# A change to a kernel

A Trainium2 kernel in raw Bass. Each change is traced through the code before it is run; then its result is given, and at the end why.

## The inputs

From the reference program:

~~~python
kernel_name = 'mk_cond_resid_d2_seqx_r8_a81c6f'
~~~

The reference program's inputs, by name, type and shape:

~~~text
x: float32 [128, 32, 128]
cond_8: float32 [128, 8]
L0_cond_skill_gate: float32 [8, 128, 512]
L0_cond_skill_up: float32 [8, 128, 512]
L0_cond_skill_down: float32 [8, 512, 128]
L0_cond_shared_gate: float32 [128, 512]
L0_cond_shared_up: float32 [128, 512]
L0_cond_shared_down: float32 [512, 128]
L1_cond_W_base: float32 [128, 128]
L1_cond_b_base: float32 [128]
L1_cond_As: float32 [8, 16, 128]
L1_cond_Bs: float32 [8, 128, 16]
~~~

## The kernel

This version passes the check below. Parts that the changes do not touch are left out, as marked.

~~~python
from contextlib import ExitStack
import numpy as np
import concourse.bass as bass
from concourse import mybir
P = 128
B, S, H, I = 128, 32, 128, 512
E, K = 8, 2
R, LORA_SCALE = 16, 2.0
NUM_MOE_LAYERS = 12
T = 16
N = T * S
TILES = B // T
HALF = E - 1
RT, RH, RN = 16, 8, 9
# ... lines 15 to 18 left out
END = NINE + RN
SLOTS = END + END % 2
W = RT * S
NB = I // P
FIRST = 3
SH = FIRST + UNITS
# ... lines 25 to 27 left out
GU = 2 * I
WC = GU + NB * H
NC = 3
WARM = 10
MARK = 5
# ... lines 33 to 56 left out
def moe_lora_kernel(nc, xT, cond, condT, skill_w, shared_w, lora_w, bias, const, outT):
    f32, f32r = mybir.dt.float32, mybir.dt.float32r
    i32, u32 = mybir.dt.int32, mybir.dt.uint32
    ALU, ACT, AX = mybir.AluOpType, mybir.ActivationFunctionType, mybir.AxisListType
    ENG = mybir.EngineType
    ds = bass.ds
    with ExitStack() as ctx:
        def sb(name, shape, dt=f32):
            return ctx.enter_context(nc.sbuf_tensor(name, shape, dt))
        def bank(name):
            return ctx.enter_context(nc.psum_tensor(name, [P, N], f32))
        def sem(name):
            return ctx.enter_context(nc.semaphore(name))
        acc = sb("acc", [P, B * S])
        x_hl = sb("x_hl", [P, 2, B * S], f32r)
# ... lines 72 to 75 left out
        sh_hi = sb("sh_hi", [P, WC], f32r)
        sh_lo = sb("sh_lo", [P, WC], f32r)
# ... lines 78 to 80 left out
        a_hi = [sb(f"a_hi{j}", [P, N], f32r) for j in range(NB)]
        a_lo = [sb(f"a_lo{j}", [P, N], f32r) for j in range(NB)]
# ... lines 83 to 92 left out
        pair, out_sb = ([w[:, i * N:(i + 1) * N] for i in range(3)] for w in w_raw)
        PAIRS, OUTS = len(pair), len(out_sb)
        const_sb = sb("const_sb", [P, C_END])
        logits = sb("logits", [P, E])
# ... lines 97 to 103 stand in the diff
        top_f = sb("top_f", [P, K])
        hot = sb("hot", [P, K, E])
        chosen = sb("chosen", [P, E])
        topsum = sb("topsum", [P, 2])
        wn = sb("wn", [P, 3, K])
        w_rep = sb("w_rep", [P, 2, K, P], f32r)
# ... lines 110 to 113 left out
        counts = sb("counts", [P, E])
        largest = sb("largest", [P, 1])
        big = sb("big", [P, E])
        first_rows = sb("first_rows", [P, E])
        put_nine = sb("put_nine", [P, E])
        odd = sb("odd", [P, E])
        before = sb("before", [P, 2, E, E])
# ... lines 121 to 133 left out
        w_slot = sb("w_slot", [P, SLOTS])
        expert_i = sb("expert_i", [1, 32], i32)
        slot_i = sb("slot_i", [1, SLOTS], i32)
        pos_i = sb("pos_i", [1, B, K], i32)
        G = [bank("G0"), bank("G1")]
        U = [bank("U0"), bank("U1")]
# ... lines 140 to 149 stand in the diff
        lora_in, bias_in, cond_er_in = sem("lora_in"), sem("bias_in"), sem("cond_er_in")
        raw_in = [sem("raw0_in"), sem("raw1_in")]
        negmax_ready, exp_done = sem("negmax_ready"), sem("exp_done")
# ... lines 153 to 159 stand in the diff
        whi_done, gate_up_lo_done = sem("whi_done"), sem("gate_up_lo_done")
        full_down_lo_done, half_down_lo_done = sem("full_down_lo_done"), sem("half_down_lo_done")
        full_gathered, half_gathered = sem("full_gathered"), sem("half_gathered")
        gate_done, up_done, down_done = sem("gate_done"), sem("up_done"), sem("down_done")
        gelu_done, mul_done = sem("gelu_done"), sem("mul_done")
        ahi_done, alo_done = sem("ahi_done"), sem("alo_done")
        y_done = sem("y_done")
        pair_done, pairs_added = sem("pair_done"), sem("pairs_added")
        zhi_done, zlo_done = sem("zhi_done"), sem("zlo_done")
        h_done, hw_done = sem("h_done"), sem("hw_done")
        hhi_done, hlo_done = sem("hhi_done"), sem("hlo_done")
        o_done, out_ready = sem("o_done"), sem("out_ready")
        stored = [sem(f"stored{i}") for i in range(OUTS)]
        dve_step = sem("dve_step")
        warm_ready, pos_ready = sem("warm_ready"), sem("pos_ready")
# ... lines 175 to 204 left out
        def first_slot(v, kind):
            if kind == "h":
                return half(v - FIRST) * RH + FULL * RT
            if kind == "m":
                return (v - FIRST - 1) * RH
# ... lines 210 to 220 stand in the diff
            sp.dma_start(acc[:, 0:N], xT[:, 0:N]).then_inc(x0_in, 16)
            sp.dma_start(const_sb[:, 0:C_EARLY], const[:, 0:C_EARLY]).then_inc(const_in, 16)
            load_shared(1)
            load_shared(2)
            for t in range(1, TILES):
                sp.dma_start(acc[:, t * N:(t + 1) * N], xT[:, t * N:(t + 1) * N]).then_inc(x_in[t - 1], 16)
            sp.dma_start(const_sb[:, C_EARLY:], const[:, C_EARLY:]).then_inc(const_rest_in, 16)
            def fetch(v, par, before=None):
                e = sp.value_load(expert_i[0:1, ds(v - FIRST, 1)], min_val=0, max_val=E - 1)
                if before == "h":
                    sp.wait_ge(half_down_lo_done, number(v - 2, before))
                elif before is not None:
                    sp.wait_ge(full_down_lo_done, number(v - 2, before))
                sp.dma_start(w_raw[par][:], skill_w[ds(e, 1)].rearrange("e p c -> p (e c)")
                             ).then_inc(raw_in[par], 16)
            sp.wait_ge(expert_ready, 1)
            fetch(FIRST, 0)
            sp.wait_ge(sh_hi_done, NC)
            for k in range(NC):
                sp.wait_ge(sh_lo_done[k], 1)
# ... lines 241 to 254 left out
            for t in range(TILES - 1):
                sp.wait_ge(out_ready, t + 1)
                sp.dma_start(outT[:, t * N:(t + 1) * N], out_sb[t % OUTS]).then_inc(stored[t % OUTS], 16)
            t = TILES - 1
            for part in range(2):
                c = halves_of[part]
                sp.wait_ge(out_ready, t + 1 + part)
                sp.dma_start(outT[:, t * N:(t + 1) * N][:, c], out_sb[t % OUTS][:, c]).then_inc(stored[t % OUTS], 16)
            for i in range(OUTS):
                sp.wait_ge(stored[i], 16 * (len(range(i, TILES, OUTS)) + (i == t % OUTS)))
        @block.tensor
        def _(pe):
            def product(out, lhs, rhs, start, stop):
                pe.matmul(out, lhs[0], rhs[0], start=start, stop=False)
                pe.matmul(out, lhs[0], rhs[1], start=False, stop=False)
                return pe.matmul(out, lhs[1], rhs[0], start=False, stop=stop)
            def down(v, par, kind, ring, j, w):
                if j == 0:
                    if not (isinstance(v, int) and v < 2):
# ... lines 274 to 283 stand in the diff
                    b = blocks * j + i
                    c = slice(GU + b * H, GU + (b + 1) * H)
                    a = (ring + j) % NB
                    last = product(D[par][:, 0:n], (w[0][:, c], w[1][:, c]),
                                   (a_hi[a][:, i * n:(i + 1) * n], a_lo[a][:, i * n:(i + 1) * n]),
# ... lines 289 to 303 stand in the diff
                if this != "s":
                    r = v - FIRST
                    x = xg_half if this == "h" else xg[buf]
                    rhs = (x[:, 0, 0:n], x[:, 1, 0:n])
                    pe.wait_ge(half_gathered if this == "h" else full_gathered, number(v, this))
                else:
# ... lines 310 to 343 stand in the diff
                        if k == j:
                            f(*args)
            lora = [(lora_hi[:, k * P:(k + 1) * P], lora_lo[:, k * P:(k + 1) * P]) for k in range(3)]
            def lora_in_products(t):
# ... lines 348 to 351 left out
                product(HB[:], lora[0], z, True, True).then_inc(h_done, 1)
# ... lines 353 to 355 left out
            def lora_out_product(t):
                pe.wait_ge(hlo_done, t + 1)
                product(OB[:], lora[2], (h_hi[:], h_lo[:]), False, True).then_inc(o_done, 1)
            pe.wait_ge(warm_ready, 1)
            for _ in range(WARM):
                pe.matmul(OB[:, 0:P], g[3][:, 0:P], g[3][:, 0:P], start=True, stop=True)
            def count_products():
                pe.wait_ge(const_in, 16)
                pe.wait_ge(chosen_ready, 1)
                pe.matmul(HB[:, 0:E], const_sb[:, C_TRI:C_ONE], chosen[:], start=True, stop=True)
                pe.matmul(HB[:, E:2 * E], const_sb[:, C_ONE:C_STEP], chosen[:], start=True, stop=True
                          ).then_inc(counts_done, 1)
            def table_products():
                pe.wait_ge(slots_ready, 1)
                pe.wait_ge(rep_ready, 1)
                for k in range(K):
                    for part in range(2):
                        pe.matmul(OB[:, 0:SLOTS], w_rep[:, part, k, :], at_slot[:, k, :],
                                  start=k + part == 0, stop=k + part == K)
                for k in range(K):
                    pe.matmul(HB[:, 0:SLOTS], b_rep[:], at_slot[:, k, :], start=k == 0, stop=k == K - 1)
                for k in range(K):
# ... lines 378 to 390 stand in the diff
                unit(v + 1, 0, "h", "m", 2)
                unit(v + 2, 1, "m", "h", 0, buf=1)
                unit(v + 3, 0, "h", "m", 0)
            unit(LATE - 1, 1, "m", "h", 2, buf=0)
# ... lines 395 to 410 left out
            for part, p in enumerate(halves_of):
                pe.wait_ge(alo_done, first_step(SH + 4, "s") + NB + part)
                last = product(D[1][:, p], (sh_hi[:, c], sh_lo[:, c]), (a_hi[1][:, p], a_lo[1][:, p]),
                               False, part == 1)
            last.then_inc(down_done, 1)
            lora_out_product(6)
            z_last = acc[:, cols(7)]
            for part, p in enumerate(halves_of):
                pe.wait_ge(y_done, ALL + part)
                pe.matmul(G[part][:, p], lora_raw[:, 0:P], z_last[:, p], start=True, stop=True).then_inc(h_done, 1)
            for part, p in enumerate(halves_of):
                pe.matmul(U[part][:, p], lora_raw[:, P:2 * P], z_last[:, p], start=True, stop=False)
                pe.wait_ge(hw_done, 8 + part)
                pe.matmul(U[part][:, p], lora_raw[:, 2 * P:3 * P], h_last[:, p], start=False, stop=True
                          ).then_inc(o_done, 1)
# ... lines 426 to 445 stand in the diff
                c = slice(k * CH, (k + 1) * CH)
                act.activation(w_hi[par][:, c], w_raw[par][:, c], ACT.Copy).then_inc(whi_done, 1)
# ... lines 448 to 455 stand in the diff
                    first = isinstance(v, int) and q < 2
                    act.wait_ge(gate_done, q + 1)
                    if not (isinstance(v, int) and q < NB):
                        act.wait_ge(alo_done, q - NB + 1)
                    w = width(this)
                    act.activation(g[(ring + j) % NB][:, 0:w], G[j % 2][:, 0:w], ACT.Gelu_apprx_tanh
                                   ).then_inc(gelu_done, 1)
                    if not (early or j == caught_up):
                        high_part(q - 1, (ring + j - 1) % NB, w if j else width(before))
                    for k, on, chunk in splits(this) if nxt else ():
                        if k == j:
                            split_weights(v + on, (par + on) % 2, chunk)
                    for k, f, args in between:
                        if k == j:
# ... lines 470 to 475 stand in the diff
                    act.wait_ge(y_done, t + UNITS + 1)
                if t > 1:
                    act.wait_ge(h_done, t - 1)
                    act.wait_ge(o_done, t - 1)
                act.activation(z_hi[t % 2][:], acc[:, cols(t)], ACT.Copy).then_inc(zhi_done, 1)
            def split_h(t):
# ... lines 482 to 484 left out
                act.activation(h_hi[:], HB[:], ACT.Copy).then_inc(hhi_done, 1)
# ... lines 486 to 490 left out
                               ).then_inc(out_ready, 1)
            def tables():
                act.wait_ge(tables_done, 1)
                act.activation(slot_i[:], HB[0:1, 0:SLOTS], ACT.Copy, scale=float(S))
# ... lines 495 to 503 stand in the diff
                unit(v + 1, 0, "h", ring=2, nxt=True)
                unit(v + 2, 1, "m", ring=0, nxt=True)
                unit(v + 3, 0, "h", ring=0, nxt=True)
            unit(LATE - 1, 1, "m", nxt=True)
# ... lines 508 to 511 left out
            def split_lora():
                act.wait_ge(lora_ready, 1)
                act.activation(lora_hi[:], lora_raw[:], ACT.Copy).then_inc(lora_hi_done, 1)
# ... lines 515 to 521 left out
            last = first_step(SH + 4, "s")
# ... lines 523 to 539 left out
            for part, p in enumerate(halves_of):
                act.wait_ge(mul_done, last + NB + part)
                act.activation(a_hi[1][:, p], g[1][:, p], ACT.Copy).then_inc(ahi_done, 1)
            output(6, OB)
            act.wait_ge(stored[7 % OUTS], 16 * (7 // OUTS))
            for part, p in enumerate(halves_of):
                act.wait_ge(o_done, 8 + part)
# ... lines 547 to 549 left out
        def _(dve):
            count = [0]
            def step(instruction):
                count[0] += 1
                instruction.then_inc(dve_step, 1)
                return count[0]
            def seen(n):
                dve.wait_ge(dve_step, n)
            dve.memset(g[3][:], 1.0).then_inc(warm_ready, 1)
# ... lines 559 to 574 stand in the diff
                dve.tensor_tensor(sh_lo[:, c], w_raw[1][:, c], sh_hi[:, c].bitcast(f32), ALU.subtract
                                  ).then_inc(sh_lo_done[k], 1)
            def split_x(t, done):
                dve.wait_ge(x_hi_done, t + 1)
# ... lines 579 to 630 stand in the diff
            def number_fulls():
                seen(count[0])
                seen(step(dve.tensor_tensor(
                    before[:, 1], tri, fulls[:].unsqueeze(1).to_broadcast([P, E, E]), ALU.mult)))
# ... lines 635 to 637 left out
            def compare_units():
# ... lines 639 to 649 left out
            def name_experts():
                seen(count[0])
                seen(step(dve.tensor_tensor(
                    past[:, 0:UNITS - 1, E - 1:], own[:, 0:UNITS - 1],
                    owner[0:1, :].unsqueeze(1).to_broadcast((1, UNITS - 1, E)), ALU.mult)))
# ... lines 655 to 660 stand in the diff
                seen(step(dve.tensor_tensor(moved[:], in_half[:], apart, ALU.mult)))
                seen(step(dve.tensor_tensor(place, at_full, moved[:], ALU.add)))
                seen(step(dve.tensor_tensor(place, place, put_nine[:], ALU.add)))
# ... lines 664 to 673 stand in the diff
                dve.tensor_tensor(w_lo[par][:, c], w_raw[par][:, c], w_hi[par][:, c].bitcast(f32),
                                  ALU.subtract).then_inc(full_down_lo_done if k == 2 else gate_up_lo_done, 1)
# ... lines 676 to 682 stand in the diff
                early = isinstance(v, int) and v < FIRST
                for j in range(steps_of(this)):
                    q = first_step(v, this) + j
                    a = (ring + j) % NB
# ... lines 687 to 693 stand in the diff
                    for k, f, args in between:
                        if k == j:
                            f(*args)
                    if early:
                        low_part(q, a)
            def finish_routed(v, par, kind):
                m, slot = rows(kind), first_slot(v, kind)
                dve.wait_ge(down_done, v + 1)
                dve.tensor_tensor(y[:, ds(slot * S, m * S)].rearrange("p (b s) -> p b s", s=S),
                                  D[par][:, 0:m * S].rearrange("p (b s) -> p b s", s=S),
                                  w_slot[:, ds(slot, m)].unsqueeze(2).to_broadcast([P, m, S]),
                                  ALU.mult).then_inc(y_done, 1)
            def finish_shared(v, par, t, added=0):
# ... lines 707 to 709 left out
                dve.tensor_tensor(acc[:, cols(t)], D[par][:], acc[:, cols(t)], ALU.add).then_inc(y_done, 1)
            def add_pairs(t, finished=0):
# ... lines 712 to 714 left out
                dve.tensor_tensor(acc[:, cols(t)], acc[:, cols(t)], pair[t % PAIRS], ALU.add).then_inc(pairs_added, 1)
# ... lines 716 to 719 left out
            def weigh_h(t, h_bank, out):
                dve.wait_ge(h_done, t + 1)
                dve.tensor_tensor(out.rearrange("p (b s) -> p b s", s=S),
                                  h_bank[:].rearrange("p (b s) -> p b s", s=S),
                                  cond_er[:, ds(t * T, T)].unsqueeze(2).to_broadcast([P, T, S]),
                                  ALU.mult).then_inc(hw_done, 1)
            def split_h(t):
                dve.wait_ge(hhi_done, t + 1)
                dve.tensor_tensor(h_lo[:], HB[:], h_hi[:].bitcast(f32), ALU.subtract).then_inc(hlo_done, 1)
            def split_steps(v, par, this, nxt):
                return [(k, split_weights, (v + on, (par + on) % 2, chunk))
                        for k, on, chunk in splits(this) if not (nxt == "h" and on == 1 and chunk == 2)]
            def mixed(v, ring, nxt="h"):
                unit(v, 1, "m", ring, split_steps(v, 1, "m", nxt) + [(3, finish_routed, (v - 1, 0, "h"))])
            def half_unit(v, ring):
# ... lines 735 to 750 stand in the diff
                mixed(v + 2, 0)
                half_unit(v + 3, 0)
            mixed(LATE - 1, 2, "f")
# ... lines 754 to 762 left out
            def scale_cond():
                dve.wait_ge(cond_er_in, 16 * R)
                dve.tensor_scalar(cond_er[:], cond_er[:], LORA_SCALE, None, ALU.mult).then_inc(dve_step, 1)
# ... lines 766 to 784 left out
            last = first_step(SH + 4, "s")
# ... lines 786 to 808 left out
            for part, p in enumerate(halves_of):
                dve.wait_ge(ahi_done, last + NB + part)
                dve.tensor_tensor(a_lo[1][:, p], g[1][:, p], a_hi[1][:, p].bitcast(f32), ALU.subtract
                                  ).then_inc(alo_done, 1)
# ... lines 813 to 815 left out
            for p in halves_of:
                dve.tensor_tensor(z_last[:, p], D[1][:, p], z_last[:, p], ALU.add).then_inc(y_done, 1)
            for part, p in enumerate(halves_of):
                rows_of = cond_er[:, ds(7 * T + part * T // 2, T // 2)].unsqueeze(2).to_broadcast([P, T // 2, S])
                dve.wait_ge(h_done, 8 + part)
# ... lines 821 to 824 left out
        def _(pool):
            pool.wait_ge(const_in, 16)
            pool.tensor_copy(b_rep[:], const_sb[:, C_B:C_B + 1].to_broadcast([P, P]))
            def split_shared(k):
                c = slice(k * CH, (k + 1) * CH)
                pool.wait_ge(sh_hi_done, k + 1)
                pool.tensor_tensor(sh_lo[:, c], w_raw[1][:, c], sh_hi[:, c].bitcast(f32), ALU.subtract
# ... lines 832 to 842 stand in the diff
                pool.tensor_tensor(x_hl[:, 1, c], acc[:, c], x_hl[:, 0, c].bitcast(f32), ALU.subtract
                                   ).then_inc(x_lo_done, 1)
            def mark_slots():
                pool.wait_ge(const_rest_in, 16)
                pool.tensor_copy(ident[:], const_sb[:, C_ID:C_END])
                pool.wait_ge(pos_ready, 1)
# ... lines 849 to 855 stand in the diff
                split_x(t)
            pool.wait_ge(tables_ready, 1)
            pool.wait_ge(x0_lo_done, 1)
            pool.wait_ge(x_lo_done, TILES - 1)
            def gather(v, kind, buf=None, after=None, its="m"):
                if after is not None:
                    its = "h" if kind == "h" else its
                    pool.wait_ge(up_done, first_step(after, its) + steps_of(its))
# ... lines 864 to 868 left out
                for i in range(rows(kind)):
                    last = pool.tensor_copy(x[:, :, i * S:(i + 1) * S], x_hl[:, :, ds(row[i], S)])
                last.then_inc(half_gathered if kind == "h" else full_gathered, 1)
            def split_down(v):
                c = slice(2 * CH, 3 * CH)
                pool.wait_ge(whi_done, NC * (v - FIRST) + NC)
# ... lines 875 to 899 left out
            def add_rows(t):
                flat = pos_i[:].rearrange("p b k -> p (b k)")
                for h in range(2):
# ... lines 903 to 910 left out
                    for i in range(T // 2):
                        c = (h * T // 2 + i) * S
                        last = pool.tensor_tensor(pair[t % PAIRS][:, c:c + S], y[:, ds(at[2 * i], S)],
# ... lines 914 to 918 left out
def kernel(**inputs):
# ... lines 920 to 922 left out
    cond = np.asarray(inputs["cond_8"])
    def packed(gate, up, down):
# ... lines 925 to 927 left out
        both = np.concatenate([gate, up], axis=-2).reshape(*lead, H, GU)
        down = np.moveaxis(down.reshape(*lead, NB, P, H), -3, -2).reshape(*lead, P, NB * H)
# ... lines 930 to 951 left out
~~~

## The check

Each version is built for the chip and then run in the instruction-level simulator with its race detector on. The run must end, and the outputs must be finite and agree with the reference within bounds. A version can fail by a data race, a semaphore race, a deadlock, NaN or inf, wrong values, a read of memory that it has not written, or a refusal by the build. The simulator fills memory that was never written with NaN and refuses most reads of bytes that still belong to an earlier tile.

## Change 1, to the kernel above

~~~diff
--- before.py
+++ after.py
@@ -97,7 +97,7 @@
         negmax = sb("negmax", [P, 2])
         expd = sb("expd", [P, E])
         expsum = sb("expsum", [P, 2])
-        gelu_unused = sb("gelu_unused", [P, 1])
+        unused = sb("unused", [P, 2])
         probs = sb("probs", [P, E])
         top = sb("top", [P, 8])
         top_i = sb("top_i", [P, 8], u32)
@@ -140,10 +140,11 @@
         D = [bank("D0"), bank("D1")]
         HB, OB = bank("HB"), bank("OB")
         POS = N - 3 * E * E
-        small = [D[0][:, k * E:(k + 1) * E] for k in range(E)]
+        small = [HB[:, (k + 2) * E:(k + 3) * E] for k in range(E)]
         ceil_count, odd_before, past_rest, start_again, at_full, apart, place, owner = small
-        tri = D[0][:, E * E:2 * E * E].rearrange("p (e f) -> p e f", f=E)
-        numbers, by_size, rank, length, to_nine = (D[0][:, (2 * E + k) * E:(2 * E + k + 1) * E] for k in range(5))
+        tri = HB[:, (2 + E) * E:(2 + 2 * E) * E].rearrange("p (e f) -> p e f", f=E)
+        numbers, by_size, rank, length, to_nine = (
+            HB[:, (2 + 2 * E + k) * E:(3 + 2 * E + k) * E] for k in range(5))
         cond_in, const_in, const_rest_in = sem("cond_in"), sem("const_in"), sem("const_rest_in")
         x0_in, shared_in = sem("x0_in"), [sem(f"shared{k}_in") for k in range(NC)]
         x_in = [sem(f"x{t}_in") for t in range(1, TILES)]
@@ -153,7 +154,7 @@
         chosen_ready, counts_done = sem("chosen_ready"), sem("counts_done")
         weights_ready, w_rep_done, rep_ready = sem("weights_ready"), sem("w_rep_done"), sem("rep_ready")
         expert_ready, slots_ready = sem("expert_ready"), sem("slots_ready")
-        tables_done, tables_ready = sem("tables_done"), sem("tables_ready")
+        tables_done, tables_ready, w_slot_ready = sem("tables_done"), sem("tables_ready"), sem("w_slot_ready")
         sh_hi_done, sh_lo_done = sem("sh_hi_done"), [sem(f"sh_lo{k}_done") for k in range(NC)]
         x_hi_done, x0_lo_done, x_lo_done = sem("x_hi_done"), sem("x0_lo_done"), sem("x_lo_done")
         lora_ready, lora_hi_done, lora_split = sem("lora_ready"), sem("lora_hi_done"), sem("lora_split")
@@ -210,11 +211,12 @@
             if kind == "n":
                 return NINE
             return (v - LATE + HALF) * RT
+        def early_u(q):
+            return (U[0], U[1], OB)[q % 3] if q < NB + 2 else U[q % 2]
         def half(r):
             return r // 2 if isinstance(r, int) else r >> 1
         @block.sync
         def _(sp):
-            sp.dma_start(logits[:], cond).then_inc(cond_in, 16)
             def load_shared(k):
                 c = slice(k * CH, (k + 1) * CH)
                 sp.dma_start(w_raw[1][:, c], shared_w[:, c]).then_inc(shared_in[k], 16)
@@ -274,10 +276,6 @@
                         pe.wait_ge(y_done, v - 1)
                     if kind != "s":
                         pe.wait_ge(half_down_lo_done if kind == "h" else full_down_lo_done, number(v, kind))
-                    elif isinstance(v, int) and v == 0:
-                        pe.wait_ge(sh_lo_done[2], 1)
-                    elif isinstance(v, int) and v == 1:
-                        pe.wait_ge(slots_ready, 1)
                 pe.wait_ge(alo_done, first_step(v, kind) + j + 1)
                 blocks, n = NB // steps_of(kind), rows(kind) * S
                 for i in range(blocks):
@@ -289,15 +287,47 @@
                                    start=b == 0, stop=b == NB - 1)
                 if b == NB - 1:
                     last.then_inc(down_done, 1)
-            def first_product(w, rhs):
+            def first_unit(count_products):
+                x_hi, x_lo = x_hl[:, 0, 0:N], x_hl[:, 1, 0:N]
+                def part(bank, w, c, x, start=False, stop=False):
+                    return pe.matmul(bank[:], w[:, c:c + P], x, start=start, stop=stop)
+                pe.wait_ge(sh_hi_done, 1)
                 pe.wait_ge(x_hi_done, 1)
-                pe.wait_ge(sh_hi_done, 1)
-                pe.matmul(G[0][:], w[0][:, 0:P], rhs[0], start=True, stop=False)
+                part(G[0], sh_hi, 0, x_hi, start=True)
+                part(U[0], sh_hi, P, x_hi, start=True)
+                pe.wait_ge(sh_lo_done[0], 1)
+                part(G[0], sh_lo, 0, x_hi)
+                part(U[0], sh_lo, P, x_hi)
                 pe.wait_ge(x0_lo_done, 1)
-                pe.matmul(G[0][:], w[0][:, 0:P], rhs[1], start=False, stop=False)
-                pe.wait_ge(sh_lo_done[0], 1)
-                pe.matmul(G[0][:], w[1][:, 0:P], rhs[0], start=False, stop=True).then_inc(gate_done, 1)
-            def unit(v, par, this, before, ring, t=None, buf=None, after_step=(), after_gate=None):
+                part(G[0], sh_hi, 0, x_lo, stop=True).then_inc(gate_done, 1)
+                part(U[0], sh_hi, P, x_lo, stop=True).then_inc(up_done, 1)
+                product(G[1][:], (sh_hi[:, 2 * P:3 * P], sh_lo[:, 2 * P:3 * P]), (x_hi, x_lo), True, True
+                        ).then_inc(gate_done, 1)
+                product(U[1][:], (sh_hi[:, 3 * P:4 * P], sh_lo[:, 3 * P:4 * P]), (x_hi, x_lo), True, True
+                        ).then_inc(up_done, 1)
+                count_products()
+                pe.wait_ge(sh_hi_done, 2)
+                pe.wait_ge(gelu_done, 1)
+                part(G[0], sh_hi, 4 * P, x_hi, start=True)
+                part(G[0], sh_hi, 4 * P, x_lo)
+                part(OB, sh_hi, 5 * P, x_hi, start=True)
+                part(OB, sh_hi, 5 * P, x_lo)
+                pe.wait_ge(sh_lo_done[1], 1)
+                part(G[0], sh_lo, 4 * P, x_hi, stop=True).then_inc(gate_done, 1)
+                part(OB, sh_lo, 5 * P, x_hi, stop=True).then_inc(up_done, 1)
+                pe.wait_ge(sh_hi_done, 3)
+                pe.wait_ge(alo_done, 1)
+                part(D[1], sh_hi, GU, a_hi[0][:], start=True)
+                part(D[1], sh_hi, GU, a_lo[0][:])
+                pe.wait_ge(gelu_done, 2)
+                product(G[1][:], (sh_hi[:, 6 * P:7 * P], sh_lo[:, 6 * P:7 * P]), (x_hi, x_lo), True, True
+                        ).then_inc(gate_done, 1)
+                product(U[0][:], (sh_hi[:, 7 * P:8 * P], sh_lo[:, 7 * P:8 * P]), (x_hi, x_lo), True, True
+                        ).then_inc(up_done, 1)
+                pe.wait_ge(sh_lo_done[2], 1)
+                part(D[1], sh_lo, GU, a_hi[0][:])
+                down(0, 1, "s", 0, 1, (sh_hi, sh_lo))
+            def unit(v, par, this, before, ring, t=None, buf=None, after_step=()):
                 w = (sh_hi, sh_lo) if this == "s" else (w_hi[par], w_lo[par])
                 w_before = (sh_hi, sh_lo) if before == "s" else (w_hi[1 - par], w_lo[1 - par])
                 blocks, n = NB // steps_of(this), rows(this) * S
@@ -310,34 +340,28 @@
                     rhs = tuple(x_hl[:, k, ds(t * N, N)] for k in range(2))
                 for j in range(steps_of(this)):
                     q = first_step(v, this) + j
-                    first = isinstance(v, int) and q < 2
                     if blocks * j % 2 == 0 and this != "s":
                         pe.wait_ge(gate_up_lo_done, 2 * r + 1 + blocks * j // 2)
-                    if j == 2 and isinstance(v, int) and v == 0:
-                        pe.wait_ge(sh_lo_done[1], 1)
-                    if not first:
-                        pe.wait_ge(gelu_done, q - 1)
-                    if isinstance(v, int) and q == 0:
-                        first_product(w, rhs)
-                    for i in range(blocks if not (isinstance(v, int) and q == 0) else 0):
+                    pe.wait_ge(gelu_done, q - 1)
+                    for i in range(blocks):
                         c = 2 * (blocks * j + i) * P
                         last = product(G[j % 2][:, i * n:(i + 1) * n], (w[0][:, c:c + P], w[1][:, c:c + P]),
                                        rhs, True, True)
-                    if not (isinstance(v, int) and q == 0):
-                        last.then_inc(gate_done, 1)
-                    if after_gate is not None and j == 0:
-                        after_gate()
-                    if not first:
-                        early = isinstance(v, int) and q < NB * FIRST + 2
-                        pe.wait_ge(alo_done if early else mul_done, q - 1)
+                    last.then_inc(gate_done, 1)
+                    early = isinstance(v, int) and v < FIRST
+                    u_bank = early_u(q) if early else U[j % 2]
+                    if isinstance(v, int) and q < NB * FIRST + 2:
+                        pe.wait_ge(alo_done, q - 2 if q < 2 * NB else q - 1)
+                    else:
+                        pe.wait_ge(mul_done, q - 1)
                     for i in range(blocks):
                         c = 2 * (blocks * j + i) * P + P
-                        last = product(U[j % 2][:, i * n:(i + 1) * n], (w[0][:, c:c + P], w[1][:, c:c + P]),
+                        last = product(u_bank[:, i * n:(i + 1) * n], (w[0][:, c:c + P], w[1][:, c:c + P]),
                                        rhs, True, True)
                     last.then_inc(up_done, 1)
                     if j >= 2:
                         down(v, par, this, ring, j - 2, w)
-                    elif before is not None:
+                    else:
                         k = steps_of(before)
                         down(v - 1, 1 - par, before, (ring - k) % NB, k - 2 + j, w_before)
                     for k, f, args in after_step:
@@ -378,13 +402,13 @@
                     last = pe.matmul((HB, OB)[k][:, POS:POS + B], pos_rep[:, k, :], ident[:],
                                      start=True, stop=True)
                 last.then_inc(tables_done, 1)
-            unit(0, 1, "s", None, 0, t=0, after_gate=count_products)
+            first_unit(count_products)
             pe.wait_ge(x_hi_done, 2)
             pe.wait_ge(x_lo_done, 1)
-            unit(1, 0, "s", "s", 0, t=1, after_step=[(2, table_products, ())])
+            unit(1, 0, "s", "s", 0, t=1)
             pe.wait_ge(x_hi_done, 3)
             pe.wait_ge(x_lo_done, 2)
-            unit(2, 1, "s", "s", 0, t=2)
+            unit(2, 1, "s", "s", 0, t=2, after_step=[(0, table_products, ())])
             unit(FIRST, 0, "h", "s", 0)
             with pe.Fori(FIRST + 1, LATE - 4, 4) as v:
                 unit(v, 1, "m", "h", 2, buf=0)
@@ -426,20 +450,24 @@
         @block.scalar
         def _(act):
             act.dma_start(w_raw[1][:, 0:CH], shared_w[:, 0:CH]).then_inc(shared_in[0], 16)
-            act.wait_ge(negmax_ready, 1)
-            act.activation(expd[:], logits[:], ACT.Exp, bias=negmax[:, 1:2], scale=1.0,
-                           accum_out=expsum[:, 0:1]).then_inc(exp_done, 1)
+            act.dma_start(logits[:], cond).then_inc(cond_in, 16)
+            act.wait_ge(warm_ready, 1)
+            act.activation(unused[:, 0:1], g[3][:, 0:1], ACT.Exp)
             def split_x(t):
                 act.wait_ge(x0_in if t == 0 else x_in[t - 1], 16)
                 act.activation(x_hl[:, 0, t * N:(t + 1) * N], acc[:, t * N:(t + 1) * N], ACT.Copy
                                ).then_inc(x_hi_done, 1)
-            split_x(0)
-            for k in range(NC):
+            def split_shared(k):
                 act.wait_ge(shared_in[k], 16)
                 c = slice(k * CH, (k + 1) * CH)
                 act.activation(sh_hi[:, c], w_raw[1][:, c], ACT.Copy).then_inc(sh_hi_done, 1)
-                if k == 0:
-                    act.activation(gelu_unused[:], negmax[:, 1:2], ACT.Gelu_apprx_tanh)
+            split_shared(0)
+            act.wait_ge(negmax_ready, 1)
+            act.activation(expd[:], logits[:], ACT.Exp, bias=negmax[:, 1:2], scale=1.0,
+                           accum_out=expsum[:, 0:1]).then_inc(exp_done, 1)
+            split_x(0)
+            act.activation(unused[:, 1:2], g[3][:, 0:1], ACT.Gelu_apprx_tanh)
+            split_shared(1)
             def split_weights(v, par, k):
                 if k == 0:
                     act.wait_ge(raw_in[par], 16 * half(v - FIRST) + 16)
@@ -448,8 +476,9 @@
             def high_part(q, a, w=N):
                 early = isinstance(q, int) and q < NB * FIRST
                 act.wait_ge(mul_done, q + 1)
-                act.activation(a_hi[a][:, 0:w], U[q % 2][:] if early else g[a][:, 0:w], ACT.Copy).then_inc(ahi_done, 1)
-            def unit(v, par, this="s", ring=2, nxt=False, between=(), caught_up=None, before="f"):
+                act.activation(a_hi[a][:, 0:w], early_u(q)[:] if early else g[a][:, 0:w], ACT.Copy).then_inc(ahi_done, 1)
+            def unit(v, par, this="s", ring=2, nxt=False, between=(), caught_up=None, before="f",
+                     after_step=()):
                 early = isinstance(v, int) and v < FIRST
                 for j in range(steps_of(this)):
                     q = first_step(v, this) + j
@@ -470,6 +499,9 @@
                             f(*args)
                     if early:
                         high_part(q, (ring + j) % NB)
+                    for k, f, args in after_step:
+                        if k == j:
+                            f(*args)
             def split_z(t):
                 act.wait_ge(pairs_added, t + 1)
                 if t >= FIRST:
@@ -495,9 +527,24 @@
                 act.activation(pos_i[:, :, 0], HB[0:1, POS:POS + B], ACT.Copy, scale=float(S))
                 act.activation(pos_i[:, :, 1], OB[0:1, POS:POS + B], ACT.Copy, scale=float(S)
                                ).then_inc(tables_ready, 1)
-            unit(0, 1, ring=0, between=[((t - 1) // 2, split_x, (t,)) for t in range(1, TILES)])
-            unit(1, 0, ring=0, between=[(3, tables, ())])
-            unit(2, 1, ring=0, nxt=True)
+                act.activation(w_slot[:], OB[:, 0:SLOTS], ACT.Copy).then_inc(w_slot_ready, 1)
+            def first_gelu(q):
+                act.wait_ge(gate_done, q + 1)
+                act.activation(g[q][:], G[q % 2][:], ACT.Gelu_apprx_tanh).then_inc(gelu_done, 1)
+            first_gelu(0)
+            first_gelu(1)
+            high_part(0, 0)
+            split_shared(2)
+            first_gelu(2)
+            split_x(1)
+            high_part(1, 1)
+            first_gelu(3)
+            high_part(2, 2)
+            split_x(2)
+            high_part(3, 3)
+            split_x(3)
+            unit(1, 0, ring=0, after_step=[(j, split_x, (4 + j,)) for j in range(NB)])
+            unit(2, 1, ring=0, nxt=True, between=[(1, tables, ())])
             unit(FIRST, 0, "h", ring=0, nxt=True, caught_up=0)
             with act.Fori(FIRST + 1, LATE - 4, 4) as v:
                 unit(v, 1, "m", ring=2, nxt=True)
@@ -559,16 +606,6 @@
             dve.wait_ge(cond_in, 16)
             seen(step(dve.reduce_max(negmax[:, 0:1], logits[:], AX.X)))
             dve.tensor_scalar(negmax[:, 1:2], negmax[:, 0:1], -1.0, None, ALU.mult).then_inc(negmax_ready, 1)
-            dve.wait_ge(exp_done, 1)
-            seen(step(dve.reciprocal(expsum[:, 1:2], expsum[:, 0:1])))
-            seen(step(dve.tensor_scalar(probs[:], expd[:], expsum[:, 1:2], None, ALU.mult)))
-            seen(step(dve.max(top[:], probs[:])))
-            found = step(dve.max_index(top_i[:], top[:], probs[:]))
-            summed = step(dve.tensor_tensor(topsum[:, 0:1], top[:, 0:1], top[:, 1:2], ALU.add))
-            seen(found)
-            index = step(dve.tensor_copy(top_f[:], top_i[:, 0:K]))
-            seen(summed)
-            inverted = step(dve.reciprocal(topsum[:, 1:2], topsum[:, 0:1]))
             def split_shared(k):
                 dve.wait_ge(sh_hi_done, k + 1)
                 c = slice(k * CH, (k + 1) * CH)
@@ -579,52 +616,60 @@
                 c = slice(t * N, (t + 1) * N)
                 dve.tensor_tensor(x_hl[:, 1, c], acc[:, c], x_hl[:, 0, c].bitcast(f32), ALU.subtract
                                   ).then_inc(done, 1)
+            split_shared(0)
+            dve.wait_ge(exp_done, 1)
+            seen(step(dve.reciprocal(expsum[:, 1:2], expsum[:, 0:1])))
+            seen(step(dve.tensor_scalar(probs[:], expd[:], expsum[:, 1:2], None, ALU.mult)))
             split_x(0, x0_lo_done)
-            split_shared(0)
+            seen(step(dve.max(top[:], probs[:])))
+            found = step(dve.max_index(top_i[:], top[:], probs[:]))
+            summed = step(dve.tensor_tensor(topsum[:, 0:1], top[:, 0:1], top[:, 1:2], ALU.add))
+            seen(found)
+            index = step(dve.tensor_copy(top_f[:], top_i[:, 0:K]))
+            seen(summed)
+            inverted = step(dve.reciprocal(topsum[:, 1:2], topsum[:, 0:1]))
             dve.wait_ge(const_in, 16)
             seen(index)
-            marked = step(dve.tensor_tensor(
+            seen(step(dve.tensor_tensor(
                 hot[:], const_sb[:, C_IOTA:C_IOTA + E].unsqueeze(1).to_broadcast([P, K, E]),
-                top_f[:].unsqueeze(2).to_broadcast([P, K, E]), ALU.is_equal))
-            seen(inverted)
-            normal = step(dve.tensor_scalar(wn[:, 0, :], top[:, 0:K], topsum[:, 1:2], None, ALU.mult))
-            seen(marked)
+                top_f[:].unsqueeze(2).to_broadcast([P, K, E]), ALU.is_equal)))
             dve.tensor_tensor(chosen[:], hot[:, 0, :], hot[:, 1, :], ALU.add).then_inc(chosen_ready, 1)
-            seen(normal)
-            scale = 1.0 / NUM_MOE_LAYERS
-            partly = step(dve.tensor_scalar(wn[:, 1, :], wn[:, 0, :], 1.0 - scale, None, ALU.mult))
-            seen(partly)
-            dve.scalar_tensor_tensor(wn[:, 2, :], wn[:, 0, :], scale, wn[:, 1, :], ALU.mult, ALU.add
-                                     ).then_inc(weights_ready, 1)
+            def normal_weights():
+                seen(inverted)
+                seen(step(dve.tensor_scalar(wn[:, 0, :], top[:, 0:K], topsum[:, 1:2], None, ALU.mult)))
+                scale = 1.0 / NUM_MOE_LAYERS
+                seen(step(dve.tensor_scalar(wn[:, 1, :], wn[:, 0, :], 1.0 - scale, None, ALU.mult)))
+                dve.scalar_tensor_tensor(wn[:, 2, :], wn[:, 0, :], scale, wn[:, 1, :], ALU.mult, ALU.add
+                                         ).then_inc(weights_ready, 1)
             rank_in, length_in = HB[:, 0:E], HB[:, E:2 * E]
             tables = (1, UNITS, E)
-            def count_units():
+            def shorten_largest():
+                dve.wait_ge(counts_done, 1)
                 step(dve.tensor_copy(tri, const_sb[:, C_TRI8:C_B].rearrange("p (e f) -> p e f", f=E)))
                 step(dve.tensor_copy(numbers, const_sb[:, C_IOTA:C_IOTA + E]))
-                dve.wait_ge(counts_done, 1)
                 seen(step(dve.scalar_tensor_tensor(
                     by_size, length_in, float(E), const_sb[:, C_IOTA:C_IOTA + E], ALU.mult, ALU.subtract)))
                 seen(step(dve.reduce_max(largest[:], by_size, AX.X)))
                 seen(step(dve.tensor_scalar(big[:], by_size, largest[:, 0:1], None, ALU.is_equal)))
-                shorter = step(dve.scalar_tensor_tensor(length, big[:], -float(RN), length_in, ALU.mult, ALU.add))
+                step(dve.scalar_tensor_tensor(length, big[:], -float(RN), length_in, ALU.mult, ALU.add))
                 step(dve.scalar_tensor_tensor(rank, big[:], -float(RN), rank_in, ALU.mult, ALU.add))
-                seen(shorter)
+            def count_units():
+                seen(count[0])
+                step(dve.tensor_scalar(first_rows[:], rank, 0.0, None, ALU.is_lt))
                 seen(step(dve.tensor_tensor(
                     more[:], length.unsqueeze(2).to_broadcast([P, E, 2 * STEPS]),
                     const_sb[:, C_STEP:C_TRI8].unsqueeze(1).to_broadcast([P, E, 2 * STEPS]), ALU.is_gt)))
                 step(dve.reduce_sum(ceil_count, more[:, :, 0:STEPS], AX.X))
                 seen(step(dve.reduce_sum(counts[:], more[:, :, STEPS:], AX.X)))
-                left = step(dve.tensor_tensor(odd[:], ceil_count, counts[:], ALU.subtract))
+                step(dve.tensor_tensor(odd[:], ceil_count, counts[:], ALU.subtract))
                 step(dve.scalar_tensor_tensor(rest[:], counts[:], -float(RT), rank, ALU.mult, ALU.add))
                 step(dve.scalar_tensor_tensor(past_rest, counts[:], -float(RT), rank, ALU.mult, ALU.add))
-                seen(left)
-                seen(step(dve.tensor_tensor(before[:, 0], tri, odd[:].unsqueeze(1).to_broadcast([P, E, E]), ALU.mult)))
-                step(dve.reduce_sum(odd_before, before[:, 0], AX.X))
             def keep_halves():
                 seen(count[0])
+                seen(step(dve.tensor_tensor(before[:, 0], tri, odd[:].unsqueeze(1).to_broadcast([P, E, E]), ALU.mult)))
+                seen(step(dve.reduce_sum(odd_before, before[:, 0], AX.X)))
                 halved = step(dve.scalar_tensor_tensor(halves[:], odd_before, float(HALF), odd[:], ALU.is_lt, ALU.mult))
                 step(dve.scalar_tensor_tensor(at_half[:], odd_before, -float(RH), rest[:], ALU.mult, ALU.add))
-                step(dve.tensor_scalar(first_rows[:], rank, 0.0, None, ALU.is_lt))
                 seen(halved)
                 step(dve.tensor_tensor(fulls[:], ceil_count, halves[:], ALU.subtract))
                 step(dve.scalar_tensor_tensor(in_half[:], past_rest, 0.0, halves[:], ALU.is_ge, ALU.mult))
@@ -655,6 +700,7 @@
                 seen(step(dve.reduce_sum(expert_f[:], past[:], AX.X)))
                 dve.tensor_copy(expert_i[:, 0:UNITS], expert_f[:]).then_inc(expert_ready, 1)
             def place_rows():
+                seen(count[0])
                 seen(step(dve.scalar_tensor_tensor(at_full, start[:], float(RT), rank, ALU.mult, ALU.add)))
                 seen(step(dve.scalar_tensor_tensor(
                     apart, at_half[:], float(NINE - RH), at_full, ALU.add, ALU.subtract)))
@@ -664,10 +710,6 @@
                 seen(step(dve.tensor_tensor(
                     place_k[:], hot[:], place.unsqueeze(1).to_broadcast([P, K, E]), ALU.mult)))
                 dve.reduce_sum(pos[:], place_k[:], AX.X).then_inc(pos_ready, 1)
-            count_units()
-            def slot_weights():
-                dve.wait_ge(tables_done, 1)
-                return step(dve.tensor_copy(w_slot[:], OB[:, 0:SLOTS]))
             def split_weights(v, par, k):
                 dve.wait_ge(whi_done, NC * (v - FIRST) + k + 1)
                 c = slice(k * CH, (k + 1) * CH)
@@ -676,7 +718,7 @@
             def low_part(q, a, w=N):
                 early = isinstance(q, int) and q < NB * FIRST
                 dve.wait_ge(ahi_done, q + 1)
-                dve.tensor_tensor(a_lo[a][:, 0:w], U[q % 2][:] if early else g[a][:, 0:w],
+                dve.tensor_tensor(a_lo[a][:, 0:w], early_u(q)[:] if early else g[a][:, 0:w],
                                   a_hi[a][:, 0:w].bitcast(f32), ALU.subtract
                                   ).then_inc(alo_done, 1)
             def unit(v, par, this="s", ring=2, between=(), caught_up=None, before="f"):
@@ -687,7 +729,8 @@
                     dve.wait_ge(gelu_done, q + 1)
                     dve.wait_ge(up_done, q + 1)
                     w = width(this)
-                    dve.tensor_tensor(U[j % 2][:] if early else g[a][:, 0:w], g[a][:, 0:w], U[j % 2][:, 0:w], ALU.mult
+                    u_bank = early_u(q) if early else U[j % 2]
+                    dve.tensor_tensor(u_bank[:] if early else g[a][:, 0:w], g[a][:, 0:w], u_bank[:, 0:w], ALU.mult
                                       ).then_inc(mul_done, 1)
                     if not (early or j == caught_up):
                         low_part(q - 1, (ring + j - 1) % NB, w if j else width(before))
@@ -735,16 +778,13 @@
                 unit(v, 0, "h", ring, split_steps(v, 0, "h", "m") + [(1, finish_routed, (v - 1, 1, "m"))])
             def full(v, par, before="f"):
                 unit(v, par, "f", 2, split_steps(v, par, "f", "f") + [(3, finish_routed, (v - 1, 1 - par, before))])
-            unit(0, 1, ring=0, between=[(0, keep_halves, ()), (0, number_fulls, ()), (1, compare_units, ()),
-                                         (2, name_experts, ()), (3, place_rows, ())])
-            unit(1, 0, ring=0, between=[(2, finish_shared, (0, 1, 0))])
-            weighed = [0]
-            def slot_weights_copied():
-                weighed[0] = slot_weights()
-            unit(2, 1, ring=0, between=split_steps(2, 1, "s", "h") + [(1, slot_weights_copied, ()),
-                                                                      (2, finish_shared, (1, 0, 1))])
+            unit(0, 1, ring=0, between=[(0, normal_weights, ()), (1, shorten_largest, ()), (2, count_units, ()),
+                                        (3, keep_halves, ())])
+            unit(1, 0, ring=0, between=[(0, number_fulls, ()), (1, compare_units, ()), (2, name_experts, ()),
+                                        (2, finish_shared, (0, 1, 0)), (3, place_rows, ())])
+            unit(2, 1, ring=0, between=split_steps(2, 1, "s", "h") + [(2, finish_shared, (1, 0, 1))])
             unit(FIRST, 0, "h", 0, split_steps(FIRST, 0, "h", "m") + [(1, finish_shared, (2, 1, 2))], caught_up=0)
-            seen(weighed[0])
+            dve.wait_ge(w_slot_ready, 1)
             with dve.Fori(FIRST + 1, LATE - 4, 4) as v:
                 mixed(v, 2)
                 half_unit(v + 1, 2)
@@ -832,11 +872,12 @@
                                    ).then_inc(sh_lo_done[k], 1)
             split_shared(1)
             split_shared(2)
-            pool.wait_ge(weights_ready, 1)
-            w_all = wn[:, 2, :].unsqueeze(2).to_broadcast([P, K, P])
-            pool.tensor_copy(w_rep[:, 0], w_all).then_inc(w_rep_done, 1)
-            pool.wait_ge(w_rep_done, 1)
-            pool.tensor_tensor(w_rep[:, 1], w_all, w_rep[:, 0].bitcast(f32), ALU.subtract).then_inc(rep_ready, 1)
+            def repeat_weights():
+                pool.wait_ge(weights_ready, 1)
+                w_all = wn[:, 2, :].unsqueeze(2).to_broadcast([P, K, P])
+                pool.tensor_copy(w_rep[:, 0], w_all).then_inc(w_rep_done, 1)
+                pool.wait_ge(w_rep_done, 1)
+                pool.tensor_tensor(w_rep[:, 1], w_all, w_rep[:, 0].bitcast(f32), ALU.subtract).then_inc(rep_ready, 1)
             def split_x(t):
                 pool.wait_ge(x_hi_done, t + 1)
                 c = slice(t * N, (t + 1) * N)
@@ -849,7 +890,9 @@
                 for k in range(K):
                     pool.tensor_scalar(at_slot[:, k, :], const_sb[:, C_IOTA:C_ID], pos[:, k:k + 1], None, ALU.is_equal)
                 pool.tensor_copy(pos_rep[:], pos[:].unsqueeze(2).to_broadcast([P, K, P])).then_inc(slots_ready, 1)
-            for t in range(1, MARK):
+            split_x(1)
+            repeat_weights()
+            for t in range(2, MARK):
                 split_x(t)
             mark_slots()
             for t in range(MARK, TILES):
~~~

### Trace

1. Hunks in order.
   - `gelu_unused` [P,1] becomes `unused` [P,2].
   - The DVE scratch `small`, `tri`, `numbers` and the rest move from D[0] to HB.
   - New semaphore `w_slot_ready`.
   - `early_u(q)` maps early up-products to U0, U1, OB. The `cond` DMA leaves SP.
   - `down` loses the waits on `sh_lo_done[2]` and `slots_ready`.
   - `first_unit` replaces `first_product` and `unit(0, ...)`. PE `unit` gets new bank and `alo_done` rules.
   - `table_products` moves from unit 1 step 2 to unit 2 step 0.
   - ACT: `cond` DMA, preload activations, reordered splits, `first_gelu` series, `after_step`, and `w_slot` written in `tables`.
   - DVE: router work is spread over units 0 and 1. `early_u` enters the multiply and `low_part`. The Fori is preceded by a wait on `w_slot_ready`.
   - Pool: `repeat_weights` runs after `split_x(1)`.

2. HB layout, E=8. Counts occupy 0:16, `small` 16:80, `tri` 80:144 (64 wide), the five others 144:184. POS = 512-192 = 320. Nothing overlaps the live counts 0:16. `HB[:, 0:SLOTS]` may overlap the scratch, so time must separate them (step 3).

3. Does the PE touch HB while DVE does? `count_products` writes HB. The DVE copies into `tri` and `numbers` now stand after `dve.wait_ge(counts_done, 1)`, where they used to precede it. The next PE write is `table_products`, behind `slots_ready`, which Pool gives after `pos_ready`, attached to the last instruction of `place_rows`. The `place` it needs was seen through `dve_step`. ACT reads HB only after `tables_done`. The ordering is complete.

4. PSUM operands. `by_size` reads `length_in` (PSUM) and const (SBUF). `length` and `rank` read `big` (SBUF) and one PSUM tensor. `before[:,0]` reads `tri` and SBUF `odd`. `halved` reads `odd_before` and SBUF `odd`. Each has one PSUM input, fp32, which VectorE may read and write.

5. Is the DVE scratch ordering kept after the moves? `shorten_largest` leaves `length` and `rank` unseen; `count_units` opens with `seen(count[0])`, before `first_rows` reads `rank` and `more` reads `length`. `odd`, `rest` and `past_rest` are covered by `seen(count[0])` in `keep_halves`, and `odd_before` by the `seen` around its reduce. `place_rows` gains its own. `normal_weights` has `seen(inverted)`. The opening of `compare_units` is left out; it is unchanged.

6. Early up-banks: q=0 U0, 1 U1, 2 OB, 3 U0, 4 U1, 5 OB, 6 U0, 7 U1, 8 U0. Each reuse needs alo_done of the previous owner.
   - q=3 needs 1: `pe.wait_ge(alo_done, 1)` stands before it.
   - q=4 needs 2, q=5 needs 3, q=6 needs 4, q=7 needs 5: the wait is q-2, giving 2, 3, 4, 5.
   - q=8 needs q=6 finished, 7: the wait is q-1=7. q=12 (FIRST, U0) follows q=10 and waits 11; q=13 waits 12.

   DVE's multiply, ACT's `high_part` and DVE's `low_part` all use `early_u(q)`. At v=FIRST, `high_part(12)` takes g, since 12 < 12 is false. The names agree.

7. G banks: q=2 waits `gelu_done` 1, q=3 waits 2, q=4 waits 3. Each is the previous reader of that bank.

8. Operands of `first_unit`. CH = 1536/3 = 512. q=0 and q=1 use columns 0:512, covered by `sh_hi_done` 1 and `sh_lo_done[0]`, with `x_hi_done` and `x0_lo_done` waited. q=2 and q=3 use 512:1024, covered by `sh_hi_done` 2 and `sh_lo_done[1]`. The D[1] products use chunk 2: `sh_hi_done` 3 before the hi parts, `sh_lo_done[2]` before the lo part. That also replaces the wait dropped from `down`.

9. Do the interleaved accumulations survive? G0, U0, OB and D1 are separate banks, and the zero region is only the bank written. D[1] has start only on its first product; `down(0, 1, "s", 0, 1)` has b=1, start False. Unit 1 then calls j=2 and j=3, and j=3 gives `down_done` 1. All four blocks are summed once.

10. The dropped `slots_ready` wait in `down` for v=1 guarded scratch in D[0]. No printed line now keeps scratch there, so the first D[0] write has no earlier user. D[1] for v=2 still waits `y_done` 1.

11. a_hi reuse: `high_part(4)` overwrites a_hi[0] after `mul_done` 5, which needs `up_done` 5. The PE issues the D[1] products reading a_hi[0] before the q=4 up-product, and matmuls complete in program order. For q=6, the reader `down(0, .., 2)` is in unit 1 step 0, before the q=6 up-product. q=5 and q=7 work the same way.

12. Deadlock at the start. ACT issues both DMAs, waits `warm_ready` (DVE's first instruction), splits chunk 0, waits `negmax_ready`. DVE does memset, `cond_in`, negmax, then `split_shared(0)` on `sh_hi_done` 1, which ACT gives before its negmax wait. Then `exp_done`, and `split_x(0)` on ACT's `x_hi_done` 1. No cycle.

13. Deadlock in unit 0. ACT `high_part(0)` needs `mul_done` 1; DVE gives it, then waits `ahi_done` 1. ACT then gives `sh_hi_done` 3 and needs `gate_done` 3. The PE reaches that with `chosen_ready`, `sh_hi_done` 2, `gelu_done` 1 and Pool's `sh_lo_done[1]`, none needing ACT's later work. DVE waits `counts_done` in step 1, and the PE issues it before q=2. `gate_done` 4 needs `alo_done` 1 and `sh_hi_done` 3, both already given. The chain continues through q=3.

14. Units 1 and 2. ACT splits x in order 0,1,2,3, then 4 to 7 in unit 1's `after_step`, so `x_hi_done` counts still match t+1. Pool needs 5 before `mark_slots`; ACT gives it after step 0 of unit 1. `place_rows` runs in DVE unit 1 step 3 and needs only q=7. The PE then waits `slots_ready` in unit 2 step 0, and ACT reads the tables in step 1. DVE at unit 1 step 2 waits `down_done` 1, which the PE gives in its step 1. No wait turns back.

15. OB between uses: `table_products` writes it after `alo_done` 7, past q=5's last reader (needs 6). ACT copies `w_slot` after `tables_done`. DVE first reads `w_slot` in `finish_routed`, after `dve.wait_ge(w_slot_ready, 1)`. The next PE write to OB waits on `hlo_done`, which DVE gives after that wait.

16. Moved reads and small buffers. The preloads read `g[3][:, 0:1]` after `warm_ready`. `first_gelu(3)` overwrites g[3] after `gate_done` 4, behind the warm matmuls in PE order and behind ACT's own reads. `logits` is read by DVE after `cond_in` 16 and by ACT after `negmax_ready`. `repeat_weights` still waits `weights_ready`. `w_raw[1]` is refilled only after SP waits all `sh_lo_done`.

17. `acc` overwrites: `finish_shared(1)` writes tile 1 after `down_done` 2, behind the PE's `x_lo_done` 1 wait, so Pool's read of tile 1 is finished. Tile 2 follows the same way with `x_lo_done` 2. One more semaphore and four more bytes do not matter.

18. Weighing: no fault found. The riskiest new access is OB as third up-bank, shared with the tables; it is closed by the `alo_done` waits q-2 and q-1 and by `w_slot_ready`. Next is the scratch in HB, closed by `counts_done` and `slots_ready`. The remaining risk sits in omitted lines. The forecast is a pass.

Verdict before the run: it passes the check (chance of passing: 88 in 100).

### Result

The version passed the check.

## Why change 1 passed

A near version failed with a data race:

~~~text
PsumBankConflict: PSUM bank conflict (core 0): DVE READ(OB) and the earlier Activation READ(OB) both use PSUM bank 7, partitions 0-31, and nothing orders them: the earlier instruction is Activation instruction #40 and engine DVE is only synchronized with Activation instructions through #37.
Prior Instruction I-1526 : ACT Activation out=[dt.int32@pos_i_set+1:[[256, 1], [2, 128]]] in=[dt.float32@OB_set+320:[[512, 1], [1, 128]], 0, 32, 0] func=ActivationFunctionType.Copy  update:S[tables_ready]++1
Current Instruction I-2209 : DVE TensorCopy wait:S[tables_done]>=1 out=[dt.float32@w_slot_set:[[306, 128], [1, 306]]] in=[dt.float32@OB_set:[[512, 128], [1, 306]]]  update:S[dve_step]++1
~~~

From that version to this one:

~~~diff
--- before.py
+++ after.py
@@ -155,5 +155,5 @@
         weights_ready, w_rep_done, rep_ready = sem("weights_ready"), sem("w_rep_done"), sem("rep_ready")
         expert_ready, slots_ready = sem("expert_ready"), sem("slots_ready")
-        tables_done, tables_ready = sem("tables_done"), sem("tables_ready")
+        tables_done, tables_ready, w_slot_ready = sem("tables_done"), sem("tables_ready"), sem("w_slot_ready")
         sh_hi_done, sh_lo_done = sem("sh_hi_done"), [sem(f"sh_lo{k}_done") for k in range(NC)]
         x_hi_done, x0_lo_done, x_lo_done = sem("x_hi_done"), sem("x0_lo_done"), sem("x_lo_done")
@@ -528,4 +528,5 @@
                 act.activation(pos_i[:, :, 1], OB[0:1, POS:POS + B], ACT.Copy, scale=float(S)
                                ).then_inc(tables_ready, 1)
+                act.activation(w_slot[:], OB[:, 0:SLOTS], ACT.Copy).then_inc(w_slot_ready, 1)
             def first_gelu(q):
                 act.wait_ge(gate_done, q + 1)
@@ -710,7 +711,4 @@
                     place_k[:], hot[:], place.unsqueeze(1).to_broadcast([P, K, E]), ALU.mult)))
                 dve.reduce_sum(pos[:], place_k[:], AX.X).then_inc(pos_ready, 1)
-            def slot_weights():
-                dve.wait_ge(tables_done, 1)
-                return step(dve.tensor_copy(w_slot[:], OB[:, 0:SLOTS]))
             def split_weights(v, par, k):
                 dve.wait_ge(whi_done, NC * (v - FIRST) + k + 1)
@@ -785,11 +783,7 @@
             unit(1, 0, ring=0, between=[(0, number_fulls, ()), (1, compare_units, ()), (2, name_experts, ()),
                                         (2, finish_shared, (0, 1, 0)), (3, place_rows, ())])
-            weighed = [0]
-            def slot_weights_copied():
-                weighed[0] = slot_weights()
-            unit(2, 1, ring=0, between=split_steps(2, 1, "s", "h") + [(1, slot_weights_copied, ()),
-                                                                      (2, finish_shared, (1, 0, 1))])
+            unit(2, 1, ring=0, between=split_steps(2, 1, "s", "h") + [(2, finish_shared, (1, 0, 1))])
             unit(FIRST, 0, "h", 0, split_steps(FIRST, 0, "h", "m") + [(1, finish_shared, (2, 1, 2))], caught_up=0)
-            seen(weighed[0])
+            dve.wait_ge(w_slot_ready, 1)
             with dve.Fori(FIRST + 1, LATE - 4, 4) as v:
                 mixed(v, 2)
~~~

OB was the weakest place. After `tables_done`, ACT's `tables` reads it at `OB[0:1, POS:POS + B]`, and the slot weights at `OB[:, 0:SLOTS]` must also be copied out.

In the near version DVE made that copy behind `dve.wait_ge(tables_done, 1)`, which orders it after the PE's table products but not after ACT's `pos_i` copy. ACT ran `tables` in unit 2, step 1, after its gelu there. DVE's wait for that gelu did not cover the later read. The message names the pair: ACT's `pos_i` copy and DVE's `w_slot` copy, both in bank 7, partitions 0-31, with DVE synchronized only through instruction #37 and the read being #40.

The deciding rule comes from the message and the PSUM page: two engines may not use one bank and quadrant together, even for two reads of disjoint columns.

Now `act.activation(w_slot[:], OB[:, 0:SLOTS], ACT.Copy).then_inc(w_slot_ready, 1)` keeps both reads on ACT. `dve.wait_ge(w_slot_ready, 1)` precedes the routed loop's reads of `w_slot`.

In the original passing kernel DVE also read OB, but ACT ran `tables` in unit 1, step 3. DVE's copy came in unit 2, step 1, behind a later `gelu_done` increment from ACT, which protected it.

On a chip. No chip run of this version is shown, and a pass in the simulator leaves that open.

The trace in hindsight. The forecast was right. Step 15 decided it: `w_slot` is copied by ACT after `tables_done`, and DVE reads the result behind `w_slot_ready`. It did not ask whether two readers may share a bank, which is the near version's fault; only its remark on who copies closes that.

One clause of step 15 rested on left-out lines: "The next PE write to OB waits on `hlo_done`". The printed `lora_out_product` passes start False, so the write that opens its group is not printed. The pass shows that the simulator found no conflict over OB there, not that the opening write waits on `hlo_done`. It also settles, for the simulator, the scratch in HB (steps 2 and 3) and the cross-engine waits (steps 12 to 14).

To carry over. When a change moves one engine's PSUM read to a later step, check every other engine that reads the same bank and quadrant, even in other columns: a shared wait on the producer does not order two readers.
